# A change to a kernel

A Trainium2 kernel in raw Bass. Each change is traced through the code before it is run; then its result is given, and at the end why.

## The inputs

From the reference program:

~~~python
kernel_name = 'mk_seq_preln_d1_jaxref_r8_9b32d2'
_drawn_inputs = setup_inputs
def setup_inputs(seed: int=0):
    np.random.seed(seed)
    _w = jnp.asarray
    def _L0_attn_setup():
        import jax, jax.numpy as jnp
        import numpy as np
        B, S, E = (2, 256, 256)
        H, KVH, D = (32, 8, 64)
        ROPE_THETA = 10000.0
        def apply_rope(t, pos):
            d = t.shape[-1]
            half = d // 2
            inv_freq = 1.0 / ROPE_THETA ** (jnp.arange(half, dtype=jnp.float32) / half)
            ang = pos[:, None].astype(jnp.float32) * inv_freq[None, :]
            cos = jnp.cos(ang)[None, None]
            sin = jnp.sin(ang)[None, None]
            t1, t2 = (t[..., :half], t[..., half:])
            return jnp.concatenate([t1 * cos - t2 * sin, t1 * sin + t2 * cos], axis=-1).astype(t.dtype)
        key = jax.random.key(seed)
        ks = jax.random.split(key, 5)
        sc = 1.0 / np.sqrt(E)
        return {'x': jax.random.normal(ks[0], (B, S, E), jnp.float32), 'Wq': jax.random.normal(ks[1], (E, H * D), jnp.float32) * sc, 'Wk': jax.random.normal(ks[2], (E, KVH * D), jnp.float32) * sc, 'Wv': jax.random.normal(ks[3], (E, KVH * D), jnp.float32) * sc, 'Wo': jax.random.normal(ks[4], (H * D, E), jnp.float32) * sc}
    _L0_attn_in = _L0_attn_setup()
    def _L0_ffn_setup():
        import jax, jax.numpy as jnp
        import numpy as np
        EPS = 1e-07
        def per_token_quant_int8(x, eps=EPS):
            absmax = jnp.max(jnp.abs(x), axis=-1, keepdims=True)
            scale = jnp.maximum(absmax, eps) / 127.0
            q = jnp.clip(jnp.round(x / scale), -128, 127).astype(jnp.int8)
            return (q, scale)
        key = jax.random.key(seed)
        k1, k2, k3, k4 = jax.random.split(key, 4)
        B, S, IN, OUT = (4, 512, 256, 256)
        x = jax.random.normal(k1, (B, S, IN), dtype=jnp.float32)
        weight = jax.random.randint(k2, (OUT, IN), -127, 128, dtype=jnp.int32).astype(jnp.int8)
        w_scale = jax.random.uniform(k3, (OUT, 1), dtype=jnp.float32) * 0.01 + 0.0001
        bias = jax.random.normal(k4, (OUT,), dtype=jnp.float32)
        return {'x': x, 'weight': weight, 'w_scale': w_scale, 'bias': bias}
    _L0_ffn_in = _L0_ffn_setup()
    _d = {'L0_attn_x': _L0_attn_in['x'], 'L0_attn_Wq': _L0_attn_in['Wq'], 'L0_attn_Wk': _L0_attn_in['Wk'], 'L0_attn_Wv': _L0_attn_in['Wv'], 'L0_attn_Wo': _L0_attn_in['Wo'], 'L0_ffn_weight': _L0_ffn_in['weight'], 'L0_ffn_w_scale': _L0_ffn_in['w_scale'], 'L0_ffn_bias': _L0_ffn_in['bias']}
    _x0 = _d['L0_attn_x']
    _d['L0_attn_x'] = jax.random.normal(jax.random.fold_in(jax.random.key(seed), 1), (4, 512, 256), dtype=_x0.dtype)
    del _x0
    return _d
def setup_inputs(seed=0):
    import zlib
    import numpy as np
    out = dict(_drawn_inputs(seed))
    spreads = {}
    factors = {}
    for name, (base, spread) in spreads.items():
        noise = np.random.default_rng([zlib.crc32(name.encode()), seed]).standard_normal(out[name].shape)
        drawn = base * np.exp(spread * noise) if base else spread * noise
        out[name] = jnp.asarray(drawn.astype(out[name].dtype))
    for name, factor in factors.items():
        out[name] = (out[name] * factor).astype(out[name].dtype)
    return out
~~~

## The kernel

This version passes the check below. Parts that the changes do not touch are left out, as marked.

~~~python
import numpy as np
import concourse.bass as bass
from concourse import mybir
from contextlib import ExitStack
BATCH, SEQ, EMB = 4, 512, 256
HEADS, KV_HEADS, HEAD_DIM = 32, 8, 64
GROUP_HEADS = HEADS // KV_HEADS
LN_EPS, QUANT_EPS, QUANT_MAX = 1e-5, 1e-7, 127.0
P = 128
TOK_TILES = BATCH * SEQ // P
Q_TILES = SEQ // P
K_TILES = EMB // P
STEPS = BATCH * KV_HEADS
UNITS = Q_TILES * GROUP_HEADS
PROJ_TILES = 3
# ... lines 16 to 24 stand in the diff
RAW_FIRST = {5: 0, 7: 1, 9: 2}
ROTATE_FIRST = {8: 0, 9: 1, 11: 2}
HIGH_FIRST = {10: 0, 12: 1, 14: 2}
MASKED = -3.0e38
PROB_SCALE = 2.0 ** 14
# ... lines 30 to 33 left out
HI, LO = 0, 1
WO_STAGES = 6
WO_CHUNKS = HEADS * HEAD_DIM // (2 * P)
DONE_TILES = TOK_TILES - Q_TILES
FINISH_LAG = 4
LN_STEPS = 5
def attention_ffn_kernel(nc: bass.Bass, x: bass.AP, w_group: bass.AP, w_value: bass.AP, w_out: bass.AP,
                         ffn_weight: bass.AP, ffn_scale: bass.AP, ffn_bias: bass.AP,
                         cos_table: bass.AP, sin_table: bass.AP, out: bass.AP):
    f32, f32r, bf16, f16 = mybir.dt.float32, mybir.dt.float32r, mybir.dt.bfloat16, mybir.dt.float16
    ALU, ACT, AX = mybir.AluOpType, mybir.ActivationFunctionType, mybir.AxisListType
# ... lines 45 to 47 left out
    with ctx:
        def sb(name, shape, dt):
            return ctx.enter_context(nc.sbuf_tensor(name, shape, dt))
        def pb(name):
            return ctx.enter_context(nc.psum_tensor(name, [P, 512], f32))
        def sem(name):
            return ctx.enter_context(nc.semaphore(name))
        ident = sb("ident", [P, P], f32)
# ... lines 56 to 59 left out
        pow_rows = sb("pow_rows", [P, KV_HEADS], f32)
        cos = sb("cos", [P, SEQ], f32)
        sin = sb("sin", [P, SEQ], f32)
        resid = sb("resid", [P, TOK_TILES, EMB], f32)
        xT = sb("xT", [P, 2, K_TILES, TOK_TILES * P], f32r)
        value = sb("value", [P, 2, TOK_TILES, KV_HEADS * HEAD_DIM], f16)
        wo = sb("wo", [P, 2, HEADS * HEAD_DIM // P, EMB], f32r)
# ... lines 67 to 73 stand in the diff
        swp = [sb(f"swp{n}", [P, SEQ], f32)[:, :] for n in range(PROJ_TILES)]
        def query_parts(it, par, j):
# ... lines 76 to 84 stand in the diff
        oT = sb("oT", [P, 2, 2 * P], f32r)
        stats = sb("stats", [P, TOK_TILES, 6], f32)
        mean_var = sb("mean_var", [P, TOK_TILES, 2], f32)
        ve = sb("ve", [P, TOK_TILES], f32)
# ... lines 89 to 110 stand in the diff
        o_bank = pb("o_bank")
        x_bank = pb("x_bank")
        const_zeroed, const_ready = sem("const_zeroed"), sem("const_ready")
        x_loaded, wv_loaded = [sem(f"x_loaded{b}") for b in range(BATCH)], sem("wv_loaded")
# ... lines 115 to 121 stand in the diff
        xn_ready, xn_turned, xT_hi, xT_lo = sem("xn_ready"), sem("xn_turned"), sem("xT_hi"), sem("xT_lo")
        v_done, v_hi, v_lo = sem("v_done"), sem("v_hi"), sem("v_lo")
        wv_step, wv_summed, pow_spread, pow_kept = sem("wv_step"), sem("wv_summed"), sem("pow_spread"), sem("pow_kept")
        proj_done, raw_kept = sem("proj_done"), sem("raw_kept")
        swapped = [sem(f"swapped{n}") for n in range(PROJ_TILES)]
# ... lines 127 to 133 stand in the diff
        amax_done, scale_step, q_ready, q_turned = sem("amax_done"), sem("scale_step"), sem("q_ready"), sem("q_turned")
        q_scaled, q_rounded, product_scaled = sem("q_scaled"), sem("q_rounded"), sem("product_scaled")
        qT_kept, ffn_done, out_scaled, biased = sem("qT_kept"), sem("ffn_done"), sem("out_scaled"), sem("biased")
        out_ready, stored = sem("out_ready"), sem("stored")
        block = ctx.enter_context(nc.Block())
        LAST = STEPS // 2 - 1
        def all_steps(eng, body):
            for s in range(STEPS):
                body(s // 2, s % 2, s == 0, s == STEPS - 1)
        def following(it, par):
            return (it, 1) if par == 0 else (it + 1, 0)
        def tile_no(it, par, j):
            return it * (2 * PROJ_TILES) + (PROJ_TILES * par + j), j, it * 2 + par
        def unit_no(it, par, u):
            return it * (2 * UNITS) + (par * UNITS + u)
        def part_no(it, par, v):
            return it * (2 * Q_TILES) + (par * Q_TILES + v)
        def query_part(it, par, v):
            if v >= 0:
                return it, par, v
# ... lines 154 to 163 stand in the diff
                sp.dma_start(raw[k][:, :], w_value[k * P:(k + 1) * P, :]).then_inc(wv_loaded, 16)
            for b in range(BATCH):
                sp.dma_start(resid[:, b * Q_TILES:(b + 1) * Q_TILES, :],
                             x_tiles[:, b * Q_TILES:(b + 1) * Q_TILES, :]).then_inc(x_loaded[b], 16)
            sp.dma_start(cos[:, :], cos_table).then_inc(tables_loaded, 16)
            sp.dma_start(sin[:, :], sin_table).then_inc(tables_loaded, 16)
            sp.dma_start(fw_raw[:, :, :], ffn_weight.rearrange("(t p) k -> p t k", p=P)).then_inc(ffn_loaded, 16)
            sp.dma_start(fscale[:, :], ffn_scale.rearrange("n o -> o n").partition_broadcast(P)).then_inc(ffn_loaded, 16)
            sp.dma_start(fbias[:, :], ffn_bias.rearrange("(o n) -> o n", o=1).partition_broadcast(P)).then_inc(ffn_loaded, 16)
            for c in range(WO_CHUNKS):
                if c >= WO_STAGES:
                    sp.wait_ge(wo_lo, c - WO_STAGES + 1)
                sp.dma_start(wo_stage[c % WO_STAGES].rearrange("p (t n) -> p t n", n=EMB),
                             w_out[c * 2 * P:(c + 1) * 2 * P, :].rearrange("(t p) n -> p t n", p=P))\
                    .then_inc(wo_loaded[c % WO_STAGES], 16)
            def swap_halves(it, par, j):
                T, ring, _ = tile_no(it, par, j)
                sp.wait_ge(raw_kept, T + 1)
                for q in range(4):
                    o = q ^ 1
                    sp.dma_start(swp[ring][32 * q:32 * q + 32, :], raw[ring][32 * o:32 * o + 32, :])\
                        .then_inc(swapped[ring], 16)
            def place_queries(it, par, j):
                T, _, _ = tile_no(it, par, j)
                sp.wait_ge(lo_kept, T + 1)
                if isinstance(it, int) and (it, par) == (0, 1):
                    sp.wait_ge(q_placed[1 - j], 64)
                    sp.wait_ge(q_placed[j], 64)
                q_hi, q_lo = query_parts(it, par, j)
                for a in range(2):
                    h = 2 * j + a
                    rows = slice(64 * a, 64 * a + 64)
                    sp.dma_start(qT[par][0:64, h, :].bitcast(f32), q_hi[rows, :].bitcast(f32)).then_inc(q_placed[j], 16)
                    sp.dma_start(qT[par][64:128, h, :].bitcast(f32), q_lo[rows, :].bitcast(f32)).then_inc(q_placed[j], 16)
            def projected(it, par):
                for j in range(PROJ_TILES):
# ... lines 200 to 209 stand in the diff
                sp.dma_start(out_tiles[:, t, :], resid[:, t, :]).then_inc(stored, 16)
            sp.wait_ge(stored, 16 * TOK_TILES)
        @block.gpsimd
        def _(pool):
            def load_group_weights(it, par):
                if not (isinstance(it, int) and it == 0):
                    pool.wait_ge(wg_lo, it * 2 + (par - 1))
                g = (it * 2 + par) % KV_HEADS
# ... lines 218 to 234 stand in the diff
            nc.gpsimd.memset(ident[:, :], 0.0).then_inc(const_zeroed, 1)
            nc.gpsimd.memset(ident_b[:, :], 0.0).then_inc(const_zeroed, 1)
            nc.gpsimd.memset(mask[:, :], 0.0).then_inc(const_zeroed, 1)
            nc.gpsimd.memset(zero[:, :], 0.0).then_inc(const_zeroed, 1)
            pool.wait_ge(const_zeroed, 4)
            for m in (ident, ident_b):
# ... lines 241 to 244 left out
            def split_group_weights(it, par):
                t = it * 2 + par
                pool.wait_ge(wg_loaded[par], it * 16 + 16)
                if not (isinstance(it, int) and it == 0):
                    pool.wait_ge(proj_done, it * 6 + (3 * par - 3))
                nc.gpsimd.tensor_tensor(wg[par][:, HI, :, :], wg_raw[par][:, :, :],
                                        zero[:, :].unsqueeze(2).broadcast_to([P, K_TILES, GROUP_COLS]),
# ... lines 252 to 257 left out
            def rotate_second(it, par, j):
                T, ring, use = tile_no(it, par, j)
                pool.wait_ge(swapped[ring], use * 64 + 64)
                nc.gpsimd.tensor_tensor(swp[ring][:, :], swp[ring][:, :], sin[:, :], ALU.mult).then_inc(rope_second, 1)
                pool.wait_ge(rope_second, T + 1)
                pool.wait_ge(rope_first, T + 1)
                nc.gpsimd.tensor_tensor(raw[ring][:, :], raw[ring][:, :], swp[ring][:, :], ALU.add).then_inc(rope_done, 1)
            def keep_low(it, par, j):
                T, ring, _ = tile_no(it, par, j)
                pool.wait_ge(hi_kept, T + 1)
                high, low = (kT[par][:, HI, :], kT[par][:, LO, :]) if j == KEYS else query_parts(it, par, j)
                nc.gpsimd.tensor_tensor(low, raw[ring][:, :], high.bitcast(f32), ALU.subtract).then_inc(lo_kept, 1)
            def rotate_and_split(it, par):
                rotate_second(it, par, 0)
                rotate_second(it, par, 1)
                keep_low(it, par, 0)
                rotate_second(it, par, KEYS)
                keep_low(it, par, 1)
# ... lines 276 to 288 stand in the diff
            all_steps(pool, step)
            def scale_columns(t):
                pool.wait_ge(product_scaled, t + 1)
                if t >= 2:
                    pool.wait_ge(biased, t - 1)
                nc.gpsimd.tensor_tensor(scaled[t % 2], row_scaled[t % 2], fscale[:, :], ALU.mult).then_inc(out_scaled, 1)
            def add_residual(t):
                pool.wait_ge(biased, t + 1)
                nc.gpsimd.tensor_tensor(resid[:, t, :], resid[:, t, :], ffn16[t % 2], ALU.add).then_inc(out_ready, 1)
# ... lines 298 to 303 left out
        def _(pe):
            def turn_xn(t):
# ... lines 306 to 308 left out
                for k in range(K_TILES):
                    last = nc.tensor.transpose(s_bank[t % 4][:, k * P:(k + 1) * P],
                                               xn[t % 2][:, k * P:(k + 1) * P], ident[:, :])
                last.then_inc(xn_turned, 1)
            def split_product(out_ap, left, right, n):
                for k in range(n):
                    for a, b in ((HI, HI), (HI, LO), (LO, HI)):
                        last = nc.tensor.matmul(out_ap, left(a, k), right(b, k),
# ... lines 317 to 338 left out
            for k in range(K_TILES):
                last = nc.tensor.matmul(o_bank[:, :], ones[:, :], wv_abs[k][:, :], start=(k == 0), stop=(k == K_TILES - 1))
            last.then_inc(wv_summed, 1)
            pe.wait_ge(wv_step, K_TILES + 2)
            for g in range(KV_HEADS):
                for a in range(2):
                    last = nc.tensor.matmul(x_bank[HEAD_DIM * a:HEAD_DIM * (a + 1), g:g + 1],
# ... lines 346 to 349 left out
            for t in range(TOK_TILES):
# ... lines 351 to 353 left out
                if t in PROJECT_FIRST:
# ... lines 355 to 357 left out
                    else:
                        pe.wait_ge(raw_kept, j)
                    project(0, 0, j)
            pe.wait_ge(fw_cast, 1)
            for n in range(K_TILES):
                for k in range(K_TILES):
                    last = nc.tensor.transpose(o_bank[:, :].bitcast(bf16)[:, k * EMB + n * P:k * EMB + (n + 1) * P],
                                               fw_b[:, n, k * P:(k + 1) * P], ident_b[:, :])
            last.then_inc(fw_turned, 1)
# ... lines 367 to 412 stand in the diff
                last.then_inc(o_turned, 1)
            def out_product(it, par, v):
                g, J = (it * 2 + par) % KV_HEADS, part_no(it, par, v)
                pe.wait_ge(oT_lo, J + 1)
                split_product(x_bank[:, 0:EMB],
# ... lines 418 to 423 stand in the diff
                nit, npar = following(it, par)
                T = it * 6 + (3 * par + 3)
                J = part_no(it, par, 0)
                for u in range(UNITS):
                    if u + LAG < UNITS:
# ... lines 429 to 443 stand in the diff
                    elif not first:
# ... lines 445 to 460 stand in the diff
            pe.wait_ge(resid_added, STEPS * Q_TILES - 1)
            out_product(LAST, 1, Q_TILES - 1)
            def turn_quant(t):
                pe.wait_ge(q_ready, t + 1)
                if t >= 2:
                    pe.wait_ge(qT_kept, t - 1)
                for k in range(K_TILES):
                    last = nc.tensor.transpose(t_bank[t % 2][:, :].bitcast(bf16)[:, k * P:(k + 1) * P],
                                               qi[t % 2][:, k * P:(k + 1) * P], ident_b[:, :])
                last.then_inc(q_turned, 1)
            def ffn_product(t):
# ... lines 472 to 474 left out
                for k in range(K_TILES):
                    last = nc.tensor.matmul(s_bank[t % 4][:, 0:EMB], qiT[t % 2][:, k, :], fwT[:, k, :],
                                            start=(k == 0), stop=(k == K_TILES - 1))
# ... lines 478 to 485 left out
        def _(act):
# ... lines 487 to 501 left out
            def keep_raw(it, par, j):
                T, ring, _ = tile_no(it, par, j)
# ... lines 504 to 506 left out
                nc.scalar.activation(raw[ring][:, :], x_bank[:, :], ACT.Copy,
                                     scale=(1.0 if j == KEYS else HEAD_DIM ** -0.5)).then_inc(raw_kept, 1)
            def keep_high(it, par, j):
                T, ring, _ = tile_no(it, par, j)
# ... lines 511 to 518 left out
            for t in range(TOK_TILES):
                act.wait_ge(xn_turned, t + 1)
                nc.scalar.activation(xT[:, HI, :, t * P:(t + 1) * P],
                                     s_bank[t % 4][:, 0:EMB].rearrange("p (k n) -> p k n", k=K_TILES),
                                     ACT.Copy).then_inc(xT_hi, 1)
# ... lines 524 to 529 left out
                if t in HIGH_FIRST:
                    keep_high(0, 0, HIGH_FIRST[t])
            keep_value(TOK_TILES - 1)
            act.wait_ge(fw_turned, 1)
            nc.scalar.activation(fwT[:, :, :].rearrange("p k n -> p (k n)"), o_bank[:, :].bitcast(bf16)[:, 0:2 * EMB],
# ... lines 535 to 554 stand in the diff
                if not (isinstance(J, int) and J == 0):
                    act.wait_ge(wo_done, J)
                nc.scalar.activation(oT[:, HI, :], output_bank(v)[:, 0:EMB], ACT.Copy).then_inc(oT_hi, 1)
# ... lines 558 to 578 stand in the diff
                act.wait_ge(scale_step, 2 * (t // Q_TILES) + 2)
                if t >= 2:
                    act.wait_ge(q_rounded, t - 1)
                nc.scalar.activation(q_real[t % 2], xn_all[:, t, :], ACT.Copy,
                                     scale=in_inv[:, t:t + 1]).then_inc(q_scaled, 1)
            def keep_quant(t):
# ... lines 585 to 587 left out
                nc.scalar.activation(qiT[t % 2].rearrange("p k n -> p (k n)"),
                                     t_bank[t % 2][:, :].bitcast(bf16)[:, 0:EMB], ACT.Copy).then_inc(qT_kept, 1)
            def scale_product(t):
# ... lines 591 to 593 left out
                nc.scalar.activation(row_scaled[t % 2], s_bank[t % 4][:, 0:EMB], ACT.Copy,
                                     scale=in_scale[:, t:t + 1]).then_inc(product_scaled, 1)
# ... lines 596 to 607 left out
        def _(dve):
# ... lines 609 to 624 left out
            def aggregate(first_tile, end_tile, done):
                for t in range(first_tile, end_tile):
                    dve.wait_ge(stats_done, done + end_tile)
                    nc.vector.bn_aggr(mean_var[:, t, :], stats[:, t, :]).then_inc(aggr_done, 1)
                dve.wait_ge(aggr_done, done + end_tile)
# ... lines 630 to 668 left out
            def rotate_first(it, par, j):
                T, ring, use = tile_no(it, par, j)
# ... lines 671 to 674 left out
            for k in range(K_TILES):
                dve.wait_ge(wv_hi, k + 1)
                nc.vector.tensor_tensor(wv[:, LO, k, :], raw[k][:, :], wv[:, HI, k, :].bitcast(f32),
                                        ALU.subtract).then_inc(wv_lo, 1)
            for t in range(TOK_TILES):
                dve.wait_ge(xT_hi, t + 1)
                cols = slice(t * P, (t + 1) * P)
                nc.vector.tensor_tensor(xT[:, LO, :, cols],
                                        s_bank[t % 4][:, 0:EMB].rearrange("p (k n) -> p k n", k=K_TILES),
                                        xT[:, HI, :, cols].bitcast(f32), ALU.subtract).then_inc(xT_lo, 1)
# ... lines 685 to 689 left out
                    wo_low(t // 2)
                if t in ROTATE_FIRST:
                    if ROTATE_FIRST[t] == 0:
                        dve.wait_ge(tables_loaded, 32)
                    rotate_first(0, 0, ROTATE_FIRST[t])
# ... lines 695 to 715 stand in the diff
                dve.wait_ge(inv_done, J + 1)
                if not (isinstance(J, int) and J == 0):
                    dve.wait_ge(o_turned, J)
                heads = lambda ap: ap.rearrange("p (h d) -> p h d", d=HEAD_DIM)
                nc.vector.scalar_tensor_tensor(out=heads(o_norm[:, :]), in0=heads(o_bank[:, 0:GROUP_HEADS * HEAD_DIM]),
                                               scalar=1.0 / (PROB_SCALE * VALUE_SCALE),
                                               in1=row_inv[:, :].unsqueeze(2).broadcast_to([P, GROUP_HEADS, HEAD_DIM]),
                                               op0=ALU.mult, op1=ALU.mult).then_inc(o_normed, 1)
            def keep_oT_low(it, par, v):
                J = part_no(it, par, v)
                dve.wait_ge(oT_hi, J + 1)
                nc.vector.tensor_tensor(oT[:, LO, :], output_bank(v)[:, 0:EMB], oT[:, HI, :].bitcast(f32),
                                        ALU.subtract).then_inc(oT_lo, 1)
            def add_product(it, par, v):
                J = part_no(it, par, v)
                b = (it * 2 + par) // KV_HEADS
                dve.wait_ge(wo_done, J + 1)
                if not (isinstance(J, int) and J == 0):
                    dve.wait_ge(resid_added, J)
                tile = resid[:, bass.ds(b * Q_TILES + query_tile(v), 1), :].rearrange("p o n -> p (o n)")
                nc.vector.tensor_tensor(tile, x_bank[:, 0:EMB], tile, ALU.add).then_inc(resid_added, 1)
            for u in range(LAG):
                maxima(0, 0, u)
# ... lines 739 to 766 stand in the diff
            def prepare(b):
                tiles = slice(b * Q_TILES, (b + 1) * Q_TILES)
                for t in range(b * Q_TILES, (b + 1) * Q_TILES):
                    nc.vector.tensor_scalar(xn_all[:, t, :], resid[:, t, :], mean_var[:, t, 0:1], rstd[:, t:t + 1],
                                            ALU.subtract, ALU.mult).then_inc(xn_ready, 1)
                for t in range(b * Q_TILES, (b + 1) * Q_TILES):
                    dve.wait_ge(xn_ready, TOK_TILES + t + 1)
                    nc.vector.tensor_reduce(in_scale[:, t:t + 1], xn_all[:, t, :], AX.X, ALU.max,
                                            apply_absolute_value=True).then_inc(amax_done, 1)
                dve.wait_ge(amax_done, (b + 1) * Q_TILES)
                nc.vector.tensor_scalar(in_scale[:, tiles], in_scale[:, tiles], QUANT_EPS, 1.0 / QUANT_MAX,
                                        ALU.max, ALU.mult).then_inc(scale_step, 1)
# ... lines 779 to 814 left out
def rope_tables():
    half = HEAD_DIM // 2
# ... lines 817 to 842 left out
~~~

## The check

Each version is built for the chip and then run in the instruction-level simulator with its race detector on. The run must end, and the outputs must be finite and agree with the reference within bounds. A version can fail by a data race, a semaphore race, a deadlock, NaN or inf, wrong values, a read of memory that it has not written, or a refusal by the build. The simulator fills memory that was never written with NaN and refuses most reads of bytes that still belong to an earlier tile.

## Change 1, to the kernel above

~~~diff
--- before.py
+++ after.py
@@ -16,9 +16,12 @@
 KEYS = 2
 GROUP_COLS = (GROUP_HEADS + 2) * HEAD_DIM
 LAG = 3
-ATTEND_LAG = 2
+ATTEND_LAG = 6
+SCORE_BANKS = 5
+PARTS, TURNED = 5, 5
 QUERY_TILES = (0, 3, 2, 1)
 PROJECT_AT = {1: 0, 2: 1, 5: 2}
+SWAP_AT, PLACE_AT = (2, 3, 6), (9, 11)
 ROTATE_AT = {4: 0, 6: 1, 8: 2}
 HIGH_AT = {6: 0, 8: 1, 10: 2}
 PROJECT_FIRST = {4: 0, 6: 1, 8: 2}
@@ -67,7 +70,6 @@
         wv = sb("wv", [P, 2, K_TILES, KV_HEADS * HEAD_DIM], f32r)
         wg_raw = [sb(f"wg_raw{n}", [P, K_TILES, GROUP_COLS], f32) for n in range(2)]
         wg = [sb(f"wg{n}", [P, 2, K_TILES, GROUP_COLS], f32r) for n in range(2)]
-        vg = [sb(f"vg{n}", [P, 2, Q_TILES, HEAD_DIM], f16) for n in range(2)]
         qT = [sb(f"qT{n}", [P, GROUP_HEADS, SEQ], f32r) for n in range(2)]
         kT = [sb(f"kT{n}", [P, 2, SEQ], f32r) for n in range(2)]
         raw = [sb(f"raw{n}", [P, SEQ], f32)[:, :] for n in range(PROJ_TILES)]
@@ -76,9 +78,9 @@
             if isinstance(it, int) and (it, par) == (0, 0):
                 return qT[1][:, j, :], qT[1][:, 2 + j, :]
             return wv[:, HI, j, :], wv[:, LO, j, :]
-        prob = [sb(f"prob{n}", [P, SEQ], f32) for n in range(4)]
-        probT = [sb(f"probT{n}", [P, 2, SEQ], f16) for n in range(4)]
-        neg_max = sb("neg_max", [P, 4], f32)
+        parts = [sb(f"parts{n}", [P, 2 * SEQ], f16) for n in range(PARTS)]
+        probT = [sb(f"probT{n}", [P, 2 * Q_TILES, P], f16) for n in range(TURNED)]
+        neg_max = sb("neg_max", [P, SCORE_BANKS], f32)
         row_sum = sb("row_sum", [P, UNITS * 2], f32)
         row_inv = sb("row_inv", [P, GROUP_HEADS], f32)
         o_norm = sb("o_norm", [P, GROUP_HEADS * HEAD_DIM], f32)
@@ -89,22 +91,23 @@
         root_t = sb("root_t", [P, TOK_TILES], f32)
         tmp = sb("tmp", [P, TOK_TILES], f32)
         rstd = sb("rstd", [P, TOK_TILES], f32)
-        fw_raw = sb("fw_raw", [P, K_TILES, EMB // 4], mybir.dt.int32)
+        fw_raw = o_norm[:, 0:K_TILES * EMB // 4].rearrange("p (k n) -> p k n", k=K_TILES).bitcast(mybir.dt.int32)
         fw_b = sb("fw_b", [P, K_TILES, EMB], bf16)
         fwT = sb("fwT", [P, K_TILES, EMB], bf16)
         fscale = sb("fscale", [P, EMB], f32)
         fbias = sb("fbias", [P, EMB], f32)
         in_scale = sb("in_scale", [P, TOK_TILES], f32)
         in_inv = sb("in_inv", [P, TOK_TILES], f32)
-        wo_stage = [prob[n][:, :] for n in range(4)] + [probT[n][:, :, :].rearrange("p a n -> p (a n)").bitcast(f32)
-                                                        for n in range(2)]
-        xn = [probT[3][:, n, :].bitcast(f32) for n in range(2)]
-        qi = [probT[0][:, n, 0:EMB].bitcast(bf16) for n in range(2)]
-        qiT = [probT[1][:, n, 0:K_TILES * P].rearrange("p (k n) -> p k n", k=K_TILES).bitcast(bf16) for n in range(2)]
+        flat = [probT[n][:, :, :].rearrange("p a n -> p (a n)") for n in range(TURNED)]
+        half = [[flat[n][:, c * SEQ:(c + 1) * SEQ] for c in range(2)] for n in range(TURNED)]
+        wo_stage = [parts[n][:, :].bitcast(f32) for n in range(4)] + [flat[n].bitcast(f32) for n in range(2)]
+        xn = [half[3][n].bitcast(f32) for n in range(2)]
+        qi = [half[0][n][:, 0:EMB].bitcast(bf16) for n in range(2)]
+        qiT = [half[1][n][:, 0:K_TILES * P].rearrange("p (k n) -> p k n", k=K_TILES).bitcast(bf16) for n in range(2)]
         wv_abs, wv_pow, wv_inv = swp, swp[0], swp[1]
         q_real, row_scaled = ([raw[n][:, c * EMB:(c + 1) * EMB] for n in range(2)] for c in range(2))
         q_magic, scaled = ([swp[n][:, c * EMB:(c + 1) * EMB] for n in range(2)] for c in range(2))
-        ffn16 = [probT[2][:, n, 0:EMB] for n in range(2)]
+        ffn16 = [half[2][n][:, 0:EMB] for n in range(2)]
         xn_all = value[:, 0, :, :].bitcast(f32)
         s_bank = [pb(f"s_bank{n}") for n in range(4)]
         t_bank = [pb(f"t_bank{n}") for n in range(2)]
@@ -115,7 +118,6 @@
         wo_loaded = [sem(f"wo_loaded{n}") for n in range(WO_STAGES)]
         tables_loaded, ffn_loaded = sem("tables_loaded"), sem("ffn_loaded")
         wg_loaded = [sem(f"wg_loaded{n}") for n in range(2)]
-        vg_loaded = [sem(f"vg_loaded{n}") for n in range(2)]
         wv_hi, wv_lo, wo_hi, wo_lo = sem("wv_hi"), sem("wv_lo"), sem("wo_hi"), sem("wo_lo")
         wg_hi, wg_lo = sem("wg_hi"), sem("wg_lo")
         stats_done, aggr_done, ln_step, root_done = sem("stats_done"), sem("aggr_done"), sem("ln_step"), sem("root_done")
@@ -127,7 +129,8 @@
         rope_first, rope_second, rope_done, hi_kept, lo_kept = sem("rope_first"), sem("rope_second"), sem("rope_done"), sem("hi_kept"), sem("lo_kept")
         q_placed = [sem(f"q_placed{n}") for n in range(2)]
         scores_done, max_done, exp_done = sem("scores_done"), sem("max_done"), sem("exp_done")
-        turned, probT_hi, probT_lo, pv_done = sem("turned"), sem("probT_hi"), sem("probT_lo"), sem("pv_done")
+        part_hi, part_lo, pv_done = sem("part_hi"), sem("part_lo"), sem("pv_done")
+        turned = [sem(f"turned{n}") for n in range(TURNED)]
         inv_done, o_normed, o_turned = sem("inv_done"), sem("o_normed"), sem("o_turned")
         oT_hi, oT_lo, wo_done, resid_added = sem("oT_hi"), sem("oT_lo"), sem("wo_done"), sem("resid_added")
         fw_cast, fw_turned, fwT_kept = sem("fw_cast"), sem("fw_turned"), sem("fwT_kept")
@@ -154,10 +157,11 @@
             return (it - 1, 1, v + Q_TILES) if par == 0 else (it, 0, v + Q_TILES)
         def query_tile(v):
             return QUERY_TILES[v]
-        def unit_bank(u):
-            return t_bank[(u + (u + 1) // 4) % 2]
+        score_banks = s_bank + [t_bank[0]]
+        def unit_bank(it, par, u):
+            return score_banks[unit_no(it, par, u) % SCORE_BANKS]
         def output_bank(v):
-            return t_bank[v % 2]
+            return t_bank[1]
         @block.sync
         def _(sp):
             for k in range(K_TILES):
@@ -200,10 +204,26 @@
                     swap_halves(it, par, j)
                 place_queries(it, par, 0)
                 place_queries(it, par, 1)
+            def turn_parts(it, par, u):
+                U, i = unit_no(it, par, u), query_tile(u // GROUP_HEADS)
+                sp.wait_ge(part_lo, U + 1)
+                if U >= TURNED:
+                    sp.wait_ge(pv_done, U - TURNED + 1)
+                sp.dma_start_transpose(probT[U % TURNED][:, 0:2 * (i + 1), :], parts[U % PARTS][:, 0:2 * (i + 1) * P])\
+                    .then_inc(turned[U % TURNED], 16)
             projected(0, 0)
             def step(it, par, first, last):
-                if not last:
-                    projected(*following(it, par))
+                nit, npar = following(it, par)
+                for u in range(UNITS):
+                    turn_parts(it, par, u)
+                    if last:
+                        continue
+                    for j in range(PROJ_TILES):
+                        if u == SWAP_AT[j]:
+                            swap_halves(nit, npar, j)
+                    for j in range(KEYS):
+                        if u == PLACE_AT[j]:
+                            place_queries(nit, npar, j)
             all_steps(sp, step)
             for t in range(TOK_TILES):
                 sp.wait_ge(out_ready, t + 1)
@@ -218,17 +238,6 @@
                 nc.gpsimd.dma_start(wg_raw[par][:, :, :],
                              w_group[bass.ds(g, 1), :, :].rearrange("o (k p) n -> p (o k) n", p=P))\
                     .then_inc(wg_loaded[par], 16)
-            def load_values(it, par):
-                s = it * 2 + par
-                b, g = s // KV_HEADS, s % KV_HEADS
-                if isinstance(s, int) and s < 2:
-                    pool.wait_ge(v_lo, TOK_TILES if s else Q_TILES)
-                if not (isinstance(it, int) and it == 0):
-                    pool.wait_ge(pv_done, unit_no(it, par, -UNITS))
-                for a in (HI, LO):
-                    nc.gpsimd.dma_start(vg[par][:, a, :, :], value[:, a, bass.ds(b * Q_TILES, Q_TILES),
-                                                                   bass.ds(g * HEAD_DIM, HEAD_DIM)])\
-                        .then_inc(vg_loaded[par], 16)
             for par in range(2):
                 load_group_weights(0, par)
             nc.gpsimd.memset(ones[:, :], 1.0).then_inc(const_ready, 1)
@@ -276,13 +285,11 @@
                 keep_low(it, par, KEYS)
             pool.wait_ge(tables_loaded, 32)
             rotate_and_split(0, 0)
-            load_values(0, 0)
             def step(it, par, first, last):
                 more = not (isinstance(it, int) and it == LAST)
                 if more:
                     load_group_weights(it + 1, par)
                 if not last:
-                    load_values(*following(it, par))
                     rotate_and_split(*following(it, par))
                 if more:
                     split_group_weights(it + 1, par)
@@ -367,46 +374,35 @@
             def scores(it, par, u):
                 i, h = query_tile(u // GROUP_HEADS), u % GROUP_HEADS
                 U, n = unit_no(it, par, u), (i + 1) * P
-                if not (isinstance(U, int) and U < 4):
-                    pe.wait_ge(exp_done, U - 3)
+                if U >= SCORE_BANKS:
+                    pe.wait_ge(part_lo, U - SCORE_BANKS + 1)
                 if u == 0:
                     pe.wait_ge(lo_kept, tile_no(it, par, KEYS)[0] + 1)
                 if u in (0, 2):
                     pe.wait_ge(q_placed[h // 2], it * 128 + (64 * par + 64))
-                bank, q = s_bank[(par * UNITS + u) % 4], qT[par][:, h, i * P:(i + 1) * P]
+                bank, q = unit_bank(it, par, u), qT[par][:, h, i * P:(i + 1) * P]
                 nc.tensor.matmul(bank[:, 0:n], q, kT[par][:, HI, 0:n], start=True, stop=False)
                 nc.tensor.matmul(bank[:, 0:n], q, kT[par][:, LO, 0:n], start=False, stop=False)
                 nc.tensor.matmul(bank[:, i * P:n], ident_b[:, :], mask[:, :], start=False, stop=True)\
                     .then_inc(scores_done, 1)
-            def turn(it, par, u):
-                i, U = query_tile(u // GROUP_HEADS), unit_no(it, par, u)
-                pe.wait_ge(exp_done, U + 1)
-                if not (isinstance(U, int) and U < 2):
-                    if u % 4:
-                        pe.wait_ge(probT_lo, U if u % 4 == 3 else U - 1)
-                    elif not (isinstance(U, int) and U == 4):
-                        pe.wait_ge(oT_lo, part_no(it, par, u // 4) - 1)
-                for k in range(i + 1):
-                    last = nc.tensor.transpose(unit_bank(u)[:, k * P:(k + 1) * P],
-                                               prob[u % 4][:, k * P:(k + 1) * P], ident[:, :])
-                last.then_inc(turned, 1)
             def attend(it, par, u):
-                h, U, ring, i = u % GROUP_HEADS, unit_no(it, par, u), u % 4, query_tile(u // GROUP_HEADS)
-                pe.wait_ge(probT_lo, U + 1)
-                if u == 0:
-                    pe.wait_ge(vg_loaded[par], it * 32 + 32)
-                if h == 0 and not (isinstance(U, int) and U == 0):
+                h, U, i = u % GROUP_HEADS, unit_no(it, par, u), query_tile(u // GROUP_HEADS)
+                b, g = (it * 2 + par) // KV_HEADS, (it * 2 + par) % KV_HEADS
+                pe.wait_ge(turned[U % TURNED], 16 * (U // TURNED) + 16)
+                if h == 0 and U:
                     pe.wait_ge(o_normed, part_no(it, par, u // GROUP_HEADS))
                 for k in range(i + 1):
-                    for a, b in ((HI, HI), (HI, LO), (LO, HI)):
+                    for a, c in ((HI, HI), (HI, LO), (LO, HI)):
                         last = nc.tensor.matmul(o_bank[:, h * HEAD_DIM:(h + 1) * HEAD_DIM],
-                                                probT[ring][:, a, k * P:(k + 1) * P], vg[par][:, b, k, :],
-                                                start=(k == 0 and (a, b) == (HI, HI)),
-                                                stop=(k == i and (a, b) == (LO, HI)))
+                                                probT[U % TURNED][:, a * (i + 1) + k, :],
+                                                value[:, c, b * Q_TILES + k, g * HEAD_DIM:(g + 1) * HEAD_DIM],
+                                                start=(k == 0 and (a, c) == (HI, HI)),
+                                                stop=(k == i and (a, c) == (LO, HI)))
                 last.then_inc(pv_done, 1)
             def turn_output(it, par, v):
-                at_end = isinstance(it, int) and (it, par, v) == (LAST, 1, Q_TILES - 1)
-                pe.wait_ge(probT_lo, unit_no(it, par, UNITS if at_end else 4 * v + 6))
+                J = part_no(it, par, v)
+                if J:
+                    pe.wait_ge(oT_lo, J)
                 pe.wait_ge(o_normed, part_no(it, par, v) + 1)
                 for a in range(2):
                     last = nc.tensor.transpose(output_bank(v)[:, a * P:(a + 1) * P], o_norm[:, a * P:(a + 1) * P], ident[:, :])
@@ -418,6 +414,7 @@
                               lambda a, k: oT[:, a, k * P:(k + 1) * P],
                               lambda c, k: wo[:, c, g * 2 + k, :], 2).then_inc(wo_done, 1)
             pe.wait_ge(xT_lo, TOK_TILES)
+            pe.wait_ge(v_lo, TOK_TILES)
             for u in range(LAG):
                 scores(0, 0, u)
             def step(it, par, first, last):
@@ -429,15 +426,13 @@
                         scores(it, par, u + LAG)
                     elif not last:
                         scores(nit, npar, u + LAG - UNITS)
-                    turn(it, par, u)
-                    if u % 4 == 0 and not (first and u < 8):
+                    if u % 4 == 0 and not (first and u < 12):
+                        pe.wait_ge(resid_added, J + (u // 4 - 3))
                         if u in (4, 8) and not last:
                             pe.wait_ge(raw_kept, T + (2 if u == 4 else 3))
-                        else:
-                            pe.wait_ge(resid_added, J + (u // 4 - 2))
-                        if first and u == 8:
+                        if first and u == 12:
                             pe.wait_ge(wo_lo, WO_CHUNKS)
-                        out_product(*query_part(it, par, u // 4 - 2))
+                        out_product(*query_part(it, par, u // 4 - 3))
                     attended = u - ATTEND_LAG
                     if attended >= 0:
                         attend(it, par, attended)
@@ -445,16 +440,20 @@
                         attend(it - 1 if par == 0 else it, 1 - par, attended + UNITS)
                     if u in PROJECT_AT and not last:
                         j = PROJECT_AT[u]
-                        if j == 1 or first:
-                            pe.wait_ge(raw_kept, T + j)
-                        else:
-                            pe.wait_ge(resid_added, J - 1 if j == 0 else J)
+                        pe.wait_ge(raw_kept, T + j)
+                        if not first:
+                            pe.wait_ge(resid_added, J - 2 if j < 2 else J - 1)
                         project(nit, npar, j)
-                    if u % 4 == 2 and not (first and u == 2):
-                        turn_output(*query_part(it, par, u // 4 - 1))
+                    if u % 4 == 2 and not (first and u < 10):
+                        turn_output(*query_part(it, par, u // 4 - 2))
             all_steps(pe, step)
             for u in range(UNITS - ATTEND_LAG, UNITS):
                 attend(LAST, 1, u)
+                if u == UNITS - 4:
+                    pe.wait_ge(resid_added, STEPS * Q_TILES - 3)
+                    out_product(LAST, 1, Q_TILES - 3)
+                if u == UNITS - 2:
+                    turn_output(LAST, 1, Q_TILES - 2)
             pe.wait_ge(resid_added, STEPS * Q_TILES - 2)
             out_product(LAST, 1, Q_TILES - 2)
             turn_output(LAST, 1, Q_TILES - 1)
@@ -535,20 +534,18 @@
                                  ACT.Copy).then_inc(fwT_kept, 1)
             def exponentials(it, par, u):
                 U, n = unit_no(it, par, u), (query_tile(u // GROUP_HEADS) + 1) * P
-                slot = par * UNITS + u
+                slot, bank = par * UNITS + u, unit_bank(it, par, u)
                 act.wait_ge(max_done, U + 1)
-                if not (isinstance(U, int) and U < 4):
-                    act.wait_ge(turned, U - 3)
-                nc.scalar.activation(prob[u % 4][:, 0:n], s_bank[slot % 4][:, 0:n], ACT.Exp,
-                                     bias=neg_max[:, slot % 4:slot % 4 + 1],
+                nc.scalar.activation(bank[:, 0:n], bank[:, 0:n], ACT.Exp,
+                                     bias=neg_max[:, U % SCORE_BANKS:U % SCORE_BANKS + 1],
                                      accum_out=row_sum[:, slot:slot + 1]).then_inc(exp_done, 1)
-            def keep_probT(it, par, u):
+            def keep_part(it, par, u):
                 U, n = unit_no(it, par, u), (query_tile(u // GROUP_HEADS) + 1) * P
-                act.wait_ge(turned, U + 1)
-                if not (isinstance(U, int) and U < 4):
-                    act.wait_ge(pv_done, U - 3)
-                nc.scalar.activation(probT[u % 4][:, HI, 0:n], unit_bank(u)[:, 0:n], ACT.Copy,
-                                     scale=PROB_SCALE).then_inc(probT_hi, 1)
+                act.wait_ge(exp_done, U + 1)
+                if U >= PARTS:
+                    act.wait_ge(turned[(U - PARTS) % TURNED], 16 * ((U - PARTS) // TURNED) + 16)
+                nc.scalar.activation(parts[U % PARTS][:, 0:n], unit_bank(it, par, u)[:, 0:n], ACT.Copy,
+                                     scale=PROB_SCALE).then_inc(part_hi, 1)
             def keep_oT(it, par, v):
                 J = part_no(it, par, v)
                 act.wait_ge(o_turned, J + 1)
@@ -558,21 +555,26 @@
             act.wait_ge(wo_lo, WO_CHUNKS)
             for u in range(LAG - 1):
                 exponentials(0, 0, u)
+            keep_part(0, 0, 0)
             def step(it, par, first, last):
                 nit, npar = following(it, par)
                 for u in range(UNITS):
-                    keep_probT(it, par, u)
                     if u + LAG - 1 < UNITS:
                         exponentials(it, par, u + LAG - 1)
                     elif not last:
                         exponentials(nit, npar, u + LAG - 1 - UNITS)
+                    if u + LAG - 2 < UNITS:
+                        keep_part(it, par, u + LAG - 2)
+                    elif not last:
+                        keep_part(nit, npar, u + LAG - 2 - UNITS)
                     if u in PROJECT_AT and not last:
                         keep_raw(nit, npar, PROJECT_AT[u])
                     if u in HIGH_AT and not last:
                         keep_high(nit, npar, HIGH_AT[u])
-                    if u % 4 == 2 and not (first and u == 2):
-                        keep_oT(*query_part(it, par, u // 4 - 1))
+                    if u % 4 == 2 and not (first and u < 10):
+                        keep_oT(*query_part(it, par, u // 4 - 2))
             all_steps(act, step)
+            keep_oT(LAST, 1, Q_TILES - 2)
             keep_oT(LAST, 1, Q_TILES - 1)
             root(1, slice(0, DONE_TILES))
             def scale_tile(t):
@@ -695,21 +697,24 @@
             value_low(TOK_TILES - 1)
             dve.wait_ge(ffn_loaded, 48)
             nc.vector.tensor_copy(fw_b[:, :, :], fw_raw[:, :, :].bitcast(mybir.dt.int8)).then_inc(fw_cast, 1)
-            def keep_probT_low(it, par, u):
+            def keep_part_low(it, par, u):
                 U, n = unit_no(it, par, u), (query_tile(u // GROUP_HEADS) + 1) * P
-                dve.wait_ge(probT_hi, U + 1)
-                nc.vector.scalar_tensor_tensor(out=probT[u % 4][:, LO, 0:n], in0=unit_bank(u)[:, 0:n], scalar=PROB_SCALE,
-                                               in1=probT[u % 4][:, HI, 0:n], op0=ALU.mult, op1=ALU.subtract)\
-                    .then_inc(probT_lo, 1)
+                dve.wait_ge(part_hi, U + 1)
+                nc.vector.scalar_tensor_tensor(out=parts[U % PARTS][:, n:2 * n], in0=unit_bank(it, par, u)[:, 0:n],
+                                               scalar=PROB_SCALE, in1=parts[U % PARTS][:, 0:n],
+                                               op0=ALU.mult, op1=ALU.subtract).then_inc(part_lo, 1)
             def maxima(it, par, u):
-                U, slot, n = unit_no(it, par, u), (par * UNITS + u) % 4, (query_tile(u // GROUP_HEADS) + 1) * P
+                U, n = unit_no(it, par, u), (query_tile(u // GROUP_HEADS) + 1) * P
+                slot = U % SCORE_BANKS
                 dve.wait_ge(scores_done, U + 1)
-                nc.vector.tensor_reduce(neg_max[:, slot:slot + 1], s_bank[slot][:, 0:n], AX.X, ALU.max,
+                nc.vector.tensor_reduce(neg_max[:, slot:slot + 1], unit_bank(it, par, u)[:, 0:n], AX.X, ALU.max,
                                         negate=True).then_inc(max_done, 1)
             def normalise_output(it, par, v):
                 J = part_no(it, par, v)
                 at = par * UNITS + v * GROUP_HEADS
                 dve.wait_ge(pv_done, J * GROUP_HEADS + GROUP_HEADS)
+                if J == 0:
+                    dve.wait_ge(fw_cast, 1)
                 if not (isinstance(J, int) and J == 0):
                     dve.wait_ge(o_normed, J)
                 nc.vector.reciprocal(row_inv[:, :], row_sum[:, at:at + GROUP_HEADS]).then_inc(inv_done, 1)
@@ -739,28 +744,27 @@
             def step(it, par, first, last):
                 nit, npar = following(it, par)
                 for u in range(UNITS):
-                    if u % 4 == 1 and not (first and u < 8):
-                        add_product(*query_part(it, par, u // 4 - 2))
-                    if u >= 1:
-                        keep_probT_low(it, par, u - 1)
-                    elif not first:
-                        keep_probT_low(it - 1 if par == 0 else it, 1 - par, UNITS - 1)
-                    if u % 4 == 3 and not (first and u == 3):
-                        keep_oT_low(*query_part(it, par, u // 4 - 1))
+                    if u % 4 == 1 and not (first and u < 12):
+                        add_product(*query_part(it, par, u // 4 - 3))
+                    keep_part_low(it, par, u)
+                    if u % 4 == 3 and not (first and u < 11):
+                        keep_oT_low(*query_part(it, par, u // 4 - 2))
                     if u + LAG < UNITS:
                         maxima(it, par, u + LAG)
                     elif not last:
                         maxima(nit, npar, u + LAG - UNITS)
-                    if u % 4 == 1 and not (first and u == 1):
-                        normalise_output(*query_part(it, par, u // 4 - 1))
+                    if u % 4 == 1 and not (first and u < 9):
+                        normalise_output(*query_part(it, par, u // 4 - 2))
                     if last and u >= Q_TILES:
                         tile_statistics(u - Q_TILES)
                     if u in ROTATE_AT and not last:
                         rotate_first(nit, npar, ROTATE_AT[u])
             all_steps(dve, step)
-            keep_probT_low(LAST, 1, UNITS - 1)
+            add_product(LAST, 1, Q_TILES - 3)
+            normalise_output(LAST, 1, Q_TILES - 2)
+            aggregate(0, DONE_TILES, TOK_TILES)
+            keep_oT_low(LAST, 1, Q_TILES - 2)
             add_product(LAST, 1, Q_TILES - 2)
-            aggregate(0, DONE_TILES, TOK_TILES)
             normalise_output(LAST, 1, Q_TILES - 1)
             normaliser(1, slice(0, DONE_TILES))
             keep_oT_low(LAST, 1, Q_TILES - 1)
~~~

### Trace

1. The hunks, in the diff's order.
   - Constants: `ATTEND_LAG` 6, `SCORE_BANKS` 5, `PARTS, TURNED` 5, 5, plus `SWAP_AT` and `PLACE_AT`.
   - `vg` is gone. `prob` and the old `probT` become five f16 `parts` and five f16 `probT`. `neg_max` gets 5 columns.
   - `fw_raw` becomes a view of `o_norm`. `wo_stage`, `xn`, `qi`, `qiT` and `ffn16` are re-viewed over `parts` and `probT`.
   - Semaphores: `part_hi`, `part_lo`, and `turned` as a list of five. `vg_loaded` is gone.
   - Scores rotate over `s_bank` and `t_bank[0]`. Outputs turn in `t_bank[1]`.
   - SP issues DMA transposes and interleaves swaps and placements. Pool drops `load_values`.
   - PE: `turn` is removed, `attend` reads `value`, out products move to v = u//4-3, and the tail grows.
   - ACT: exp in place in PSUM, then `keep_part`. DVE: `keep_part_low`, shifted output work, and a new tail.

2. Views. `parts` holds 1024 f16 = 2048 B, which is 512 f32, the size of a two-tile `wo_stage` chunk (2*256). `xn` is 512 f16 = 256 f32. `fw_raw` takes 128 f32 columns of `o_norm`, shaped [P,2,64]; as int8 that is [P,2,256], matching `fw_b`. Could `o_norm` be overwritten before the cast reads it? `if J == 0: dve.wait_ge(fw_cast, 1)` precedes the first normalisation.

3. Score banks. Does `scores(U)` overwrite a bank still in use? For U=5 it waits `part_lo` >= 1, the last reader of unit 0; for U=100, `part_lo` >= 96, which covers unit 95. The same wait covers `neg_max[:, U % 5]`. Unit 4 first uses `t_bank[0]`; the new `pe.wait_ge(v_lo, TOK_TILES)` stands ahead of it. Exp in place waits `max_done`, `keep_part` waits `exp_done`, and `keep_part_low` waits `part_hi`, so ACT and DVE never meet in a bank. The PSUM output of exp is f32, a legal write.

4. Transposes. The dtype is f16, the destination is SBUF, the issuer is SP, and there are 128 partitions. The Trainium skill forbids two transposing streams in flight; all of these come from SP. Slot reuse: turn(U) waits `pv_done` >= U-4, so unit U-5 has been read. `keep_part(U)` waits for the transpose of U-5 on `turned[U % 5]`. Can one semaphore carry two DMAs in flight? Turn(U) on slot U%5 follows attend(U-5), which waited the full 16*(...)+16. No.
   Block order: HI fills columns 0..n and LO fills n..2n, so the blocks are a*(i+1)+k, as `attend` indexes them.

5. `value` is now read directly. `xn_all` overlays `value[:, 0]`. `prepare(b)` for batches 0 to 2 touches tiles that the last step no longer reads (b=3 there). Its calls are in the lines left out; nothing printed puts `prepare(3)` early.

6. `x_bank` in a middle step, with J its first part and T its next tile.
   - u=0: out(-3) waits `resid_added` J-3.
   - u=1 and u=2: project 0 and 1 wait `raw_kept` T and T+1, and `resid_added` J-2.
   - u=4: out(-2) waits `raw_kept` T+2.
   - u=5: project 2 waits `resid_added` J-1.
   - u=8: out(-1) waits `raw_kept` T+3.
   - u=12: out(0) waits `resid_added` J.
   
   All are covered. In the first step the u=8 product is skipped, so out(0) at u=12 has no `raw_kept` wait after project 2. Is ACT's read of `x_bank` then unordered? PE at u=12 first issues scores(15), waiting `part_lo` >= 11. That needs ACT's keep_part(10) at iteration 9, behind `keep_raw` of iteration 5 on the strict-FIFO ACT queue. The order is indirect but present.

7. Progress in the first step. SP turn(U) waits `pv_done` U-4, reached in PE iteration U+1. Placements at SP 9 and 11 therefore need PE 10 and 12, while PE needs `q_placed` only at 13 and 15. Normalise(0) at DVE 9 needs `pv_done` 4, from PE 9; attend(4) at PE 10 needs `o_normed` 1. Turn_output(0) at PE 10, `keep_oT` at ACT 10, low at DVE 11, out at PE 12 and add at DVE 13 follow in order. The steady loop moves.
   The swaps at SP 2, 3, 6 need PE 3, 4, 7, ahead of DVE's rotations at 4, 6, 8.

8. The tail, in numbers. LAST = 15, and `part_no(15,1,v)` = 124+v. When the last step loop ends, PE has attended up to unit 9 and issued out_product v=0 at u=12, so `wo_done` = 125. DVE has normalised v=1 at u=13, so `o_normed` = 126, and has added v=0.

9. PE tail: `for u in range(UNITS - ATTEND_LAG, UNITS): attend(LAST, 1, u)` covers 10, 11, 12, and so on. Units 10 and 11 complete part 2. At u=12, h = 0, so `pe.wait_ge(o_normed, part_no(it, par, u // GROUP_HEADS))` waits for 124+3 = 127. Only after that attend does `if u == UNITS - 4` issue `out_product(LAST, 1, Q_TILES - 3)`, the product v=1 that brings `wo_done` to 126.

10. DVE tail: the first call is `add_product(LAST, 1, Q_TILES - 3)`, v=1, J=125, with `dve.wait_ge(wo_done, J + 1)` = 126. `normalise_output(LAST, 1, Q_TILES - 2)`, the one that lifts `o_normed` from 126 to 127, stands behind it.
    Can anything else give either count? `wo_done` is incremented only by `out_product` on PE, and `o_normed` only by `normalise_output` on DVE. In the last step's loop u=12 is the final product (v = 12//4-3 = 0) and u=13 the final normalisation (v = 13//4-2 = 1). Neither missing increment exists elsewhere. PE waits for DVE's 127 and DVE waits for PE's 126: a cycle.

11. Does the loop body avoid this shape? In a middle step the product of part p comes at PE u=0, its add at DVE u=1, then the normalisation of part p+1 also at DVE u=1. The attend with h=0 comes at PE u=2, after the product. The tail puts that attend ahead of the product, reversing the order. ACT cannot help: it waits in `keep_oT(LAST, 1, Q_TILES - 2)` for `o_turned`.

12. Weighing. The tail cycle holds on every schedule. The first-step `x_bank` ordering is indirect but closed by FIFO order, and the transpose operands look legal. The forecast is that the run proceeds through the last step, then stops with PE before attend(12) and DVE before add_product(v=1): a deadlock.

Verdict before the run: it deadlocks (chance of passing: 3 in 100).

### Result

The version deadlocked.

~~~text
DeadlockException: Deadlock detected!
simulate(): machine quiescent with 20 timeline(s) still parked — deadlock:
  Core 0: PE waits for DVE, DVE waits for PE.
  Core 0: PE is stuck at I-12595 (Matmult, kernel.py:396): o_normed (Sem162) is 126 and must be >= 127. DVE I-20417 (TensorScalarPtr, kernel.py:725) would add 1, but comes 5 instructions after I-20410, where DVE is stuck; 1 more instruction would add
~~~

## Trying a fix

Steps 9 and 10 found it: Matmult I-12595 is attend(12) needing `o_normed` 127. DVE's missing increment stands behind `add_product` for v=1. Product v=1 must precede attend(12), immediately after attend(11), giving the PE order that step 11 describes; the other tail handoffs need no reordering.

~~~diff
--- before.py
+++ after.py
@@ -450,5 +450,5 @@
             for u in range(UNITS - ATTEND_LAG, UNITS):
                 attend(LAST, 1, u)
-                if u == UNITS - 4:
+                if u == UNITS - 5:
                     pe.wait_ge(resid_added, STEPS * Q_TILES - 3)
                     out_product(LAST, 1, Q_TILES - 3)
~~~

After attend(11), `pv_done` is 508 and product v=1 has its inputs: `resid_added` 125 and `oT_lo` 126. It gives `wo_done` 126, so DVE adds v=1 and normalises v=2, releasing attend(12) at 127. Turn_output for v=2 then stays after attend(14), and the last two products follow their additions. The counts close. The remaining risk is a race or a value fault in the reused buffers that the deadlock hid, including in left-out final-stage lines. Chance of passing: 80 in 100.

The patched version passed the check.

The run confirms that the tails now finish and that the outputs pass; the patched version was not run on a chip. The patch cures the fault and adds no wait.

- "must precede attend(12)" holds only for the printed DVE order. Putting `normalise_output` for v=2 ahead of `add_product` for v=1 would also break the cycle.
- "the last two products follow their additions" is false: each waits for the addition of the part before it.

## Why change 1 failed

The deciding rule comes from the code and the message: each engine's queue stands behind an unmet wait. A product and the `attend` that waits, through DVE's queue, on that product's add have to be issued in that order.

Before the change `ATTEND_LAG` was 2, so the tail attended only units 14 and 15. Neither has h=0, so no attend there waited for `o_normed`.

A chip (not run) would hang too: the hang page of the Trainium skill names an unsatisfiable set of waits as a cause.

The trace in hindsight. The forecast was right, and for the right cause: steps 8 to 10 have the counts exactly, and step 11 shows why the loop body escapes.

Step 7 is false in one place. Under "Progress in the first step" it says "The swaps at SP 2, 3, 6 need PE 3, 4, 7". There `if U >= TURNED` skips the `pv_done` wait for units 2 and 3, so only the swap at 6 needs PE 7 (`pv_done` 2). Of PE's work the first two need nothing later than the projections of PE 1 and 2, through `raw_kept`.

Step 5 rested on left-out calls of `prepare`. The patched version, with the same transposes, views and `x_bank` waits, passed, which settles those doubts for the simulator only.

To carry over. When a software pipeline's lag grows and its drain is written by hand, list each engine's tail calls in order with the semaphore counts left by the loop. Then check that every product is issued before the attend whose `o_normed` wait depends, through DVE's queue, on that product's add.
